# A change to a kernel

A Trainium2 kernel in raw Bass. Each change is traced through the code before it is run; then its result is given, and at the end why.

## The inputs

From the reference program:

~~~python
kernel_name = 'mk_pixart_seq_d1_seqx_r4_4d4d7d'
~~~

The reference program's inputs, by name, type and shape:

~~~text
x: float32 [4, 1024, 256]
cond_1024: float32 [4, 256]
ctx_768: float32 [4, 77, 192]
L0_xcond_ln1_w: float32 [256]
L0_xcond_ln1_b: float32 [256]
L0_xcond_g1_w: float32 [256, 256]
L0_xcond_g1_b: float32 [256]
L0_xcond_b1_w: float32 [256, 256]
L0_xcond_b1_b: float32 [256]
L0_xcond_ln2_w: float32 [256]
L0_xcond_ln2_b: float32 [256]
L0_xcond_g2_w: float32 [256, 256]
L0_xcond_g2_b: float32 [256]
L0_xcond_b2_w: float32 [256, 256]
L0_xcond_b2_b: float32 [256]
L0_xcond_sa_wq: float32 [256, 1024]
L0_xcond_sa_wkv: float32 [256, 2048]
L0_xcond_sa_wo: float32 [1024, 256]
L0_xcond_sa_bo: float32 [256]
L0_xcond_ca_lnc_w: float32 [192]
L0_xcond_ca_lnc_b: float32 [192]
L0_xcond_ca_wq: float32 [256, 1024]
L0_xcond_ca_wkv: float32 [192, 2048]
L0_xcond_ca_wo: float32 [1024, 256]
L0_xcond_ca_bo: float32 [256]
L0_xcond_ff_w1: float32 [256, 1024]
L0_xcond_ff_b1: float32 [1024]
L0_xcond_ff_w2: float32 [1024, 256]
L0_xcond_ff_b2: float32 [256]
~~~

## The kernel

This version passes the check below. Parts that the changes do not touch are left out, as marked.

~~~python
from contextlib import ExitStack
import numpy as np
import concourse.bass as bass
from concourse import mybir
F32 = mybir.dt.float32
F16 = mybir.dt.float16
ALU = mybir.AluOpType
ACT = mybir.ActivationFunctionType
AX_X = mybir.AxisListType.X
P = 128
B, N, D = 4, 1024, 256
M, DC = 77, 192
H, DH = 16, 64
MID = H * DH
HID = 4 * D
PAIRS = H // 2
TT = N // P
KD = D // P
KM = MID // P
HALF = N // 2
DH2 = 2 * DH
EPS = 1e-5
WS = 64.0
MS = 64.0
# ... lines 25 to 28 left out
def prepare(nc, tag, consts, x_src, cond, norm, weights, xT_hi, xT_lo, context=None):
    lnw, lnb, gw, gb, bw, bb = norm
    with ExitStack() as ctx:
        def sb(name, shape, dt=F32):
            return ctx.enter_context(nc.sbuf_tensor(f"{tag}_{name}", shape, dt))
        sems = []
        ctx.callback(clear_semaphores, nc, sems)
        def sem(name):
            sems.append(nc.alloc_semaphore(f"{tag}_{name}"))
            return sems[-1]
# ... lines 39 to 55 left out
        shift = sb("shift", [P, B, TT])
        ps_gate = ctx.enter_context(nc.psum_tensor(f"{tag}_gate", [P, 2, KD, B], F32))
        ps_t = [ctx.enter_context(nc.psum_tensor(f"{tag}_t{i}", [P, HALF], F32)) for i in range(4)]
# ... lines 59 to 61 left out
        s_x = [sem(f"s_x{b}") for b in range(B)]
# ... lines 63 to 284 left out
def split_product(pe, out, k_tiles, lhs, rhs, lhs_at, rhs_at, start=True, stop=True):
    terms = [(k, a, b) for k in k_tiles for a, b in ((0, 0), (1, 0), (0, 1))]
    for i, (k, a, b) in enumerate(terms):
        ins = pe.matmul(out, lhs[a][lhs_at(k)], rhs[b][rhs_at(k)], start=(start and i == 0),
                        stop=(stop and i == len(terms) - 1))
    return ins
# ... lines 291 to 293 left out
        ts = slice(t * P, (t + 1) * P)
# ... lines 295 to 307 left out
def self_attention(nc, consts, x_src, x_dst, bo, xT, wq, wk, wv, wo):
    NK = N // P
    G = B * PAIRS
    ropeC, ropeS, ones32 = consts["ropeC"], consts["ropeS"], consts["ones32"]
# ... lines 312 to 314 left out
    with ExitStack() as ctx:
        def sb(name, shape, dt=F32):
            return ctx.enter_context(nc.sbuf_tensor(f"sa_{name}", shape, dt))
        def ps(name, shape):
            return ctx.enter_context(nc.psum_tensor(f"sa_{name}", shape, F32))
        def sem(name):
            return ctx.enter_context(nc.semaphore(f"sa_{name}"))
# ... lines 322 to 324 left out
        raw = sb("raw", [P, 2, N])
        swp = sb("swp", [P, 2, N])
        v_pair = sb("v_pair", [P, NK, P])
        probs = sb("probs", [P, 2, 2, N])
        acc = sb("acc", [P, 2, N])
        rise = sb("rise", [P, N])
        o_pair = sb("o_pair", [P, N])
        sums = sb("sums", [P, HALF])
        few = sb("few", [P, 16])
        inv = sb("inv", [P, N])
        o_hi = sb("o_hi", [P, PAIRS, N], F16)
        o_lo = sb("o_lo", [P, PAIRS, N], F16)
        xr = sb("xr", [P, TT, D])
        bo_row = sb("bo_row", [P, 1, D])
        ident = sb("ident", [P, P])
        mx = sb("mx", [P, 2, 2 * TT])
        m_rows = sb("m_rows", [2 * TT, P], F16)
        m_line = sb("m_line", [P, N], F16)
        m_ones = sb("m_ones", [P, P], F16)
        ps_s = [ps(f"ps_s{i}", [P, N]) for i in range(2)]
        ps_o = ps("ps_o", [P, N])
        ps_t = ps("ps_t", [P, N])
        turn = [ps_t[:, 0:HALF], ps_t[:, HALF:N]]
        s_init = sem("s_init")
        s_bo = sem("s_bo")
        s_x = sem("s_x")
        s_xb = sem("s_xb")
        s_kq = [sem("s_k"), sem("s_q")]
        s_kq_r = [sem("s_k_r"), sem("s_q_r")]
        s_swap = [sem("s_swapk"), sem("s_swapq")]
        s_mul = [sem("s_mulk"), sem("s_mulq")]
        s_rot = [sem("s_rotk"), sem("s_rotq")]
# ... lines 357 to 366 left out
        s_mt_r = sem("s_mt_r")
        s_line = sem("s_line")
        s_st = sem("s_st")
        s_p = sem("s_p")
        s_acc = [sem("s_acc0"), sem("s_acc1")]
        s_pv = sem("s_pv")
        s_oev = sem("s_oev")
        s_sum = sem("s_sum")
        s_sum_r = sem("s_sum_r")
# ... lines 376 to 379 left out
        s_div = sem("s_div")
        s_ohi = sem("s_ohi")
        s_ot = sem("s_ot")
        s_y = sem("s_y")
        s_yr = sem("s_yr")
        s_out = sem("s_out")
        block = ctx.enter_context(nc.Block())
        scratch = nc.dram_tensor("sa_scratch", (4, HALF), F32, kind="Internal").ap()
        x_v = x_src.rearrange("b (t p) d -> b p t d", p=P)
        y_v = x_dst.rearrange("b (t p) d -> b p t d", p=P)
        def half(c):
            return slice(c * HALF, (c + 1) * HALF)
        def rows(x):
            return slice(DH * x, DH * x + DH)
# ... lines 394 to 409 left out
        def y_bank(b, t):
            if b < B - 1:
                return turn[0 if t in (2, 6) else 1][:, 0:D]
            places = [ps_s[0][:, 0:D], ps_s[0][:, HALF:HALF + D], ps_s[1][:, 0:D], ps_s[1][:, HALF:HALF + D],
                      turn[0][:, 0:D], turn[1][:, 0:D], ps_o[:, 0:D], ps_o[:, HALF:HALF + D]]
            return places[t]
# ... lines 416 to 422 left out
        def _(sp):
# ... lines 424 to 427 left out
            def line(j):
                sp.wait_ge(s_mt_r, j + 1)
                for x in range(2):
                    sp.dma_start(m_line[DH * x:DH * x + 1, :], m_rows[TT * x:TT * x + TT, :]).then_inc(s_line, 16)
            def gather_sums(g):
                sp.wait_ge(s_sum_r, g + 1)
                for n in range(4):
                    sp.dma_start(few[32 * n:32 * n + 32, :], sums[32 * n:32 * n + 1, :]).then_inc(s_few, 16)
            def spread_inverses(g):
                sp.wait_ge(s_rec, g + 1)
                if g >= 1:
                    sp.wait_ge(s_inv, 64 * g)
                sp.dma_start(scratch.rearrange("n (i k) -> (n i) k", k=16), few[:]).then_inc(s_scr, 16)
                sp.wait_ge(s_scr, 16 * (g + 1))
                for c in range(2):
                    for x in range(2):
                        sp.dma_start(inv[rows(x), half(c)],
                                     scratch[2 * c + x].partition_broadcast(DH)).then_inc(s_inv, 16)
# ... lines 446 to 481 left out
        def _(pool):
# ... lines 483 to 493 left out
        def _(pe):
            def project(j, i, c):
                b, pair = j // PAIRS, j % PAIRS
                cols = slice(pair * P, (pair + 1) * P)
                split_product(pe, projected(j, i, c), range(KD), (wk, wq)[i], xT, lambda k: (slice(None), k, cols),
                              lambda k: (slice(None), b, k, half(c))).then_inc(s_kq[i], 1)
            def project_v(j, c):
                b, pair = j // PAIRS, j % PAIRS
                cols = slice(pair * P, (pair + 1) * P)
                for q in range(4):
                    ks = slice((4 * c + q) * P, (4 * c + q + 1) * P)
                    ins = split_product(pe, v_bank(j, c)[:, q * P:(q + 1) * P], range(KD), xT, wv,
                                        lambda k, ks=ks: (slice(None), b, k, ks),
# ... lines 507 to 519 left out
            def scores(g, kt, c, shifted=True):
# ... lines 521 to 528 left out
                ks, s = slice(kt * P, (kt + 1) * P), g % 3
# ... lines 530 to 535 left out
            def shift(c):
                for x in range(2):
                    ins = pe.matmul(ps_s[c][:, half(x)], m_ones[rows(x), :], m_line[rows(x), half(c)],
                                    start=False, stop=True)
                ins.then_inc(s_st, 1)
            def values(g, kt, c):
                pe.wait_ge(s_p, score_count(g, kt, c))
                if kt == 0 and g >= 1:
                    pe.wait_ge(s_oev, 2 * (g - 1) + c + 1)
                if kt == 0:
                    pe.wait_ge(s_v_r, 2 * g + 1)
                if kt == NK // 2:
                    pe.wait_ge(s_v_r, 2 * g + 2)
                for x in range(2):
                    ins = pe.matmul(ps_o[rows(x), half(c)], v_pair[:, kt, rows(x)],
                                    probs[:, kt % 2, c, half(x)], start=(kt == 0), stop=(kt == NK - 1))
                ins.then_inc(s_pv, 1)
            def totals(g):
                for c in range(2):
                    pe.wait_ge(s_acc[c], (NK - 1) * (g + 1))
                for c in range(2):
                    for x in range(2):
                        n = 2 * c + x
                        ins = pe.matmul(turn[1][32 * n:32 * n + 32, :], ones32[:, 0:32], acc[:, c, half(x)],
                                        start=True, stop=True)
                ins.then_inc(s_sum, 1)
            def output(b, t, ks, start, stop):
                ts = slice(t * P, (t + 1) * P)
                return split_product(pe, y_bank(b, t), ks, (o_hi, o_lo), wo, lambda k: (slice(None), k, ts),
                                     lambda k: (slice(None), k, slice(None)), start, stop)
# ... lines 566 to 677 left out
        def _(act):
# ... lines 679 to 705 left out
            def evacuate_o(g, c):
                act.wait_ge(s_pv, 2 * NK * (g + 1) - 1 + c)
                if g >= 1:
                    act.wait_ge(s_ot, 2 * (g - 1) + c + 1)
                act.activation(o_pair[:, half(c)], ps_o[:, half(c)], ACT.Copy).then_inc(s_oev, 1)
            def evacuate_sums(g):
                act.wait_ge(s_sum, g + 1)
                if g >= 1:
                    act.wait_ge(s_few, 64 * g)
                act.activation(sums[:], turn[1], ACT.Copy).then_inc(s_sum_r, 1)
# ... lines 716 to 766 left out
        def _(dve):
# ... lines 768 to 782 left out
            def maxima(j, t):
                dve.wait_ge(s_base, TT * j + t + 1)
                for x in range(2):
                    at = x * TT + t
# ... lines 787 to 800 left out
            def reciprocals(g):
                dve.wait_ge(s_few, 64 * (g + 1))
                dve.reciprocal(few[:], few[:]).then_inc(s_rec, 1)
            def divide(g, c):
                cs = half(c)
                dve.wait_ge(s_inv, 64 * (g + 1))
                dve.wait_ge(s_oev, 2 * g + c + 1)
                dve.tensor_tensor(o_pair[:, cs], o_pair[:, cs], inv[:, cs], ALU.mult).then_inc(s_div, 1)
# ... lines 809 to 815 left out
            def residual(b, t):
                dve.wait_ge(s_y, TT * b + t + 1)
                dve.scalar_tensor_tensor(out=xr[:, t, :], in0=y_bank(b, t), scalar=1.0 / WS, in1=xr[:, t, :],
                                         op0=ALU.mult, op1=ALU.add).then_inc(s_yr, 1)
# ... lines 820 to 881 left out
def project_context(nc, consts, cT, wk, wv, hi, lo, v_all):
    ropeC, ropeS = consts["ropeC"], consts["ropeS"]
    PH = PAIRS // 2
    with ExitStack() as ctx:
        def sb(name, shape, dt=F32):
            return ctx.enter_context(nc.sbuf_tensor(f"cv_{name}", shape, dt))
        sems = []
        ctx.callback(clear_semaphores, nc, sems)
        def sem(name):
            sems.append(nc.alloc_semaphore(f"cv_{name}"))
            return sems[-1]
        raw = sb("raw", [P, PAIRS, B, M])
        swp = sb("swp", [P, PAIRS, B, M])
# ... lines 895 to 900 left out
        s_swap = [sem(f"s_swap{n}") for n in range(2)]
        s_cos = sem("s_cos")
        s_sin = sem("s_sin")
        s_rot = sem("s_rot")
# ... lines 905 to 907 left out
        def half(n):
            return slice(n * PH, (n + 1) * PH)
        @block.sync
        def _(sp):
            for n in range(2):
                sp.wait_ge(s_k_r, PH * (n + 1))
                sp.dma_start(swp[0:P:2, half(n)], raw[1:P:2, half(n)]).then_inc(s_swap[n], 16)
                sp.dma_start(swp[1:P:2, half(n)], raw[0:P:2, half(n)]).then_inc(s_swap[n], 16)
            for n in range(2):
                sp.wait_ge(s_swap[n], 32)
        @block.tensor
        def _(pe):
            for pair in range(PAIRS):
                split_product(pe, banks[pair][:, 0:B * M].rearrange("p (b m) -> p b m", m=M), range(KD), wk, cT,
                              lambda k: (slice(None), k, slice(pair * P, (pair + 1) * P)),
                              lambda k: (slice(None), slice(None), k, slice(0, M))).then_inc(s_k_w, 1)
            for n in range(2 * B):
                b, cs = n // 2, slice(n % 2 * HALF, (n % 2 + 1) * HALF)
                pe.wait_ge(s_k_r, n + 1)
                split_product(pe, banks[n][0:M, :], range(KD), cT, wv, lambda k: (slice(None), b, k, slice(0, M)),
                              lambda k: (slice(None), k, cs)).then_inc(s_v_w, 1)
        @block.scalar
        def _(act):
            for pair in range(PAIRS):
                act.wait_ge(s_k_w, pair + 1)
                act.activation(raw[:, pair], banks[pair][:, 0:B * M].rearrange("p (b m) -> p b m", m=M), ACT.Copy,
                               scale=1.0 / WS).then_inc(s_k_r, 1)
            for n in range(2 * B):
                act.wait_ge(s_v_w, n + 1)
                act.activation(v_all[:, n // 2, n % 2 * HALF:(n % 2 + 1) * HALF], banks[n][0:M, :], ACT.Copy,
                               scale=1.0 / WS).then_inc(s_v_r, 1)
                if n in (1, 5):
                    i = n // 4
                    act.wait_ge(s_rot, i + 1)
                    act.activation(hi[:, half(i)], rot[:, half(i)], ACT.Copy).then_inc(s_hi, 1)
        @block.vector
        def _(dve):
            def rows(buffer, n):
                return buffer[:, half(n)].rearrange("p a b m -> p (a b) m")
            def table(rope):
                return rope[:, 0:M].rearrange("p (a m) -> p a m", a=1).broadcast_to([P, PH * B, M])
            for n in range(2):
                dve.wait_ge(s_k_r, PH * (n + 1))
                dve.tensor_tensor(rows(rot, n), rows(raw, n), table(ropeC), ALU.mult).then_inc(s_cos, 1)
            for n in range(2):
                dve.wait_ge(s_swap[n], 32)
                dve.tensor_tensor(rows(swp, n), rows(swp, n), table(ropeS), ALU.mult).then_inc(s_sin, 1)
                dve.wait_ge(s_cos, n + 1)
                dve.wait_ge(s_sin, n + 1)
                dve.tensor_tensor(rows(rot, n), rows(rot, n), rows(swp, n), ALU.add).then_inc(s_rot, 1)
# ... lines 958 to 960 left out
def cross_attention(nc, consts, x_src, x_dst, bo, xT, k_hi, k_lo, v_all, wq, wo):
    G = B * PAIRS
    ropeC, ropeS, ones32 = consts["ropeC"], consts["ropeS"], consts["ones32"]
    with ExitStack() as ctx:
        def sb(name, shape, dt=F32):
            return ctx.enter_context(nc.sbuf_tensor(f"ca_{name}", shape, dt))
        def ps(name, shape):
            return ctx.enter_context(nc.psum_tensor(f"ca_{name}", shape, F32))
        def sem(name):
            return ctx.enter_context(nc.semaphore(f"ca_{name}"))
# ... lines 971 to 990 stand in the diff
        ps_t = ps("ps_t", [P, N])
# ... lines 992 to 1002 stand in the diff
        s_lo = sem("s_lo")
        s_base = sem("s_base")
        s_max = sem("s_max")
        s_mt = sem("s_mt")
        s_mt_r = sem("s_mt_r")
        s_line = sem("s_line")
        s_st = sem("s_st")
        s_p = sem("s_p")
        s_pv = sem("s_pv")
        s_oev = sem("s_oev")
        s_sum = sem("s_sum")
        s_sum_r = sem("s_sum_r")
        s_few = sem("s_few")
        s_rec = sem("s_rec")
        s_scr = sem("s_scr")
        s_inv = sem("s_inv")
        s_div = sem("s_div")
        s_ohi = sem("s_ohi")
# ... lines 1021 to 1027 stand in the diff
        y_v = x_dst.rearrange("b (t p) d -> b p t d", p=P)
        def half(c):
# ... lines 1030 to 1053 stand in the diff
                    sp.wait_ge(s_scr, 16 * g)
                sp.dma_start(few[:], sums[0:P:32, :]).then_inc(s_few, 16)
            def spread_inverses(g):
                sp.wait_ge(s_rec, g + 1)
                if g >= 1:
                    sp.wait_ge(s_inv, 32 * g)
                    sp.wait_ge(s_div, g)
                sp.dma_start(scratch.rearrange("n (i k) -> (n i) k", k=16), few[:]).then_inc(s_scr, 16)
                sp.wait_ge(s_scr, 16 * (g + 1))
# ... lines 1063 to 1111 stand in the diff
                b, pair = j // PAIRS, j % PAIRS
                cols = slice(pair * P, (pair + 1) * P)
                split_product(pe, turn[c], range(KD), wq, xT, lambda k: (slice(None), k, cols),
                              lambda k: (slice(None), b, k, half(c))).then_inc(s_q, 1)
            def bases(g):
                b, pair = g // PAIRS, g % PAIRS
                for t in range(TT):
                    at = t // 4 * HALF + t % 4 * M
                    for x in range(2):
                        ins = pe.matmul(ps_s[:, x, at:at + M],
                                        hi[rows(x), g % 3, t * P:(t + 1) * P], k_hi[rows(x), pair, b, :],
                                        start=True, stop=True)
                ins.then_inc(s_base, 1)
            def scores(g):
                b, pair, s = g // PAIRS, g % PAIRS, g % 3
                for c in range(2):
                    for n, (k, q) in enumerate(((k_hi, hi), (k_lo, hi), (k_hi, lo))):
# ... lines 1129 to 1140 stand in the diff
                    pe.wait_ge(s_p, 2 * g + c + 1)
                    if g >= 1:
# ... lines 1143 to 1161 stand in the diff
                    if j >= 1:
                        pe.wait_ge(s_q_r, 2 * (j - 1) + c + 1)
                    project(j, c)
            pe.wait_ge(s_init, 3)
            pe.wait_ge(s_bo, 32)
            for g in range(G):
                pe.wait_ge(s_hi, g + 1)
# ... lines 1169 to 1231 stand in the diff
                act.wait_ge(s_q, 2 * j + c + 1)
                if j >= 2:
                    act.wait_ge(s_lo, j - 1)
                act.activation(raw[:, j % 2, half(c)], turn[c], ACT.Copy, scale=1.0 / WS).then_inc(s_q_r, 1)
            def high(j):
                act.wait_ge(s_rot, j + 1)
                act.activation(hi[:, j % 3, :], raw[:, j % 2, :], ACT.Copy).then_inc(s_hi, 1)
            def row(g):
# ... lines 1240 to 1256 stand in the diff
                    act.wait_ge(s_few, 16 * g)
# ... lines 1258 to 1264 stand in the diff
            high(0)
            high(1)
# ... lines 1267 to 1285 stand in the diff
            evacuate_o(G - 1, 0)
            evacuate_o(G - 1, 1)
            evacuate_sums(G - 1)
            high_output(G - 2)
            high_output(G - 1)
# ... lines 1291 to 1301 stand in the diff
            def maxima(g):
                dve.wait_ge(s_base, g + 1)
                banks = ps_s.rearrange("p c (x n) -> p (c x) n", x=2)[:, :, 0:4 * M]
                dve.reduce_max(mx[:, g % 2, :], banks.rearrange("p a (t m) -> p a t m", m=M), AX_X).then_inc(s_max, 1)
            def reciprocals(g):
                dve.wait_ge(s_few, 16 * (g + 1))
                dve.reciprocal(few[:], few[:]).then_inc(s_rec, 1)
# ... lines 1309 to 1328 stand in the diff
            low(0)
            for g in range(G):
                maxima(g)
                if g + 1 < G:
                    low(g + 1)
                if g >= 3:
# ... lines 1335 to 1357 stand in the diff
            return ctx.enter_context(nc.sbuf_tensor(f"{tag}_{name}", shape, dt))
        def sem(name):
            return ctx.enter_context(nc.semaphore(f"{tag}_{name}"))
        hid = sb("hid", [P, 2, N])
        h_hi = sb("h_hi", [P, KM, N], F16)
        h_lo = sb("h_lo", [P, KM, N], F16)
        xr = sb("xr", [P, 2, TT, D])
        b1_col = sb("b1_col", [P, KM])
        b2_row = sb("b2_row", [P, 1, D])
        ps_h = [ctx.enter_context(nc.psum_tensor(f"{tag}_ps_h{i}", [P, N], F32)) for i in range(2)]
        ps_y = [ctx.enter_context(nc.psum_tensor(f"{tag}_ps_y{i}", [P, HALF], F32)) for i in range(4)]
        s_b = sem("s_b")
        s_x = [sem("s_x0"), sem("s_x1")]
        s_xb = sem("s_xb")
# ... lines 1372 to 1375 left out
        s_y = sem("s_y")
        s_yr = sem("s_yr")
        s_out = sem("s_out")
        block = ctx.enter_context(nc.Block())
        x_v = x_src.rearrange("b (t p) d -> b p t d", p=P)
        y_v = x_dst.rearrange("b (t p) d -> b p t d", p=P)
        @block.sync
        def _(sp):
# ... lines 1384 to 1386 left out
            sp.dma_start(xr[:, 0], x_v[0]).then_inc(s_x[0], 16)
            for b in range(B):
                if b + 1 < B:
                    if b >= 1:
                        sp.wait_ge(s_out, 16 * b)
                    sp.dma_start(xr[:, 1 - b % 2], x_v[b + 1]).then_inc(s_x[1 - b % 2], 16)
                sp.wait_ge(s_yr, 1 + TT * b + TT)
                sp.dma_start(y_v[b], xr[:, b % 2]).then_inc(s_out, 16)
            sp.wait_ge(s_out, 16 * B)
        @block.tensor
        def _(pe):
            with pe.Fori(0, B) as b:
                for m in range(KM):
                    n = KM * b + m
                    if m >= 2:
                        pe.wait_ge(s_g, 1 + n - 1)
                    else:
                        pe.wait_ge(s_g, 1 + KM * b)
                    for c in range(2):
                        cs, ms = slice(c * HALF, (c + 1) * HALF), slice(m * P, (m + 1) * P)
                        ins = split_product(pe, ps_h[m % 2][:, cs], range(KD), w1, xT, lambda k, ms=ms: (slice(None), k, ms),
                                            lambda k, cs=cs: (slice(None), b, k, cs))
                    ins.then_inc(s_h, 1)
                pe.wait_ge(s_yr, 1 + TT * b)
                output_projection(pe, h_hi, h_lo, w2, [t[:, 0:D] for t in ps_y], s_y, s_yr, b, s_lo, 1)
        @block.scalar
        def _(act):
            act.sem_inc(s_g, 1)
            act.wait_ge(s_b, 32)
            with act.Fori(0, B) as b:
                for m in range(KM):
                    act.wait_ge(s_h, KM * b + m + 1)
                    if m >= 2:
                        act.wait_ge(s_lo, 1 + KM * b + m - 1)
                    act.activation(hid[:, m % 2, :], ps_h[m % 2][:, :], ACT.Gelu, bias=b1_col[:, m:m + 1],
                                   scale=1.0 / WS).then_inc(s_g, 1)
        @block.vector
        def _(dve):
            dve.sem_inc(s_yr, 1)
            dve.sem_inc(s_lo, 1)
            dve.wait_ge(s_b, 32)
            with dve.Fori(0, B // 2) as bb:
                for par in range(2):
                    b = bb * 2 + par
                    dve.wait_ge(s_x[par], 16 * bb + 16)
                    dve.tensor_tensor(xr[:, par], xr[:, par], b2_row[:].broadcast_to([P, TT, D]),
                                      ALU.add).then_inc(s_xb, 1)
                    for m in range(KM):
                        n = KM * b + m + 1
# ... lines 1436 to 1440 left out
                    dve.wait_ge(s_xb, b + 1)
                    for t in range(TT):
                        dve.wait_ge(s_y, TT * b + t + 1)
                        dve.scalar_tensor_tensor(out=xr[:, par, t, :], in0=ps_y[t % 4][:, 0:D], scalar=1.0 / WS,
                                                 in1=xr[:, par, t, :], op0=ALU.mult, op1=ALU.add).then_inc(s_yr, 1)
def load_constants(nc, consts, cosines, sines):
    with ExitStack() as ctx:
        ident = ctx.enter_context(nc.sbuf_tensor("const_ident", [P, P], F32))
        s_load = ctx.enter_context(nc.semaphore("const_load"))
        s_made = ctx.enter_context(nc.semaphore("const_made"))
        block = ctx.enter_context(nc.Block())
        @block.sync
        def _(sp):
            sp.dma_start(ident[:], consts["identity"]).then_inc(s_load, 16)
            sp.dma_start(consts["ropeC"][:], cosines).then_inc(s_load, 16)
            sp.dma_start(consts["ropeS"][:], sines).then_inc(s_load, 16)
            sp.wait_ge(s_load, 48)
        @block.vector
        def _(dve):
            dve.memset(consts["ones32"][:], 1.0).then_inc(s_made, 1)
            dve.wait_ge(s_load, 48)
            dve.tensor_copy(consts["ident16"][:], ident[:]).then_inc(s_made, 1)
def program(nc, a, identity, cosines, sines, out):
    with ExitStack() as top:
        def keep(name, shape, dt=F32):
            return top.enter_context(nc.sbuf_tensor(name, shape, dt))
        consts = {"identity": identity, "ident16": keep("ident16", [P, P], F16),
                  "ropeC": keep("ropeC", [P, N]), "ropeS": keep("ropeS", [P, N]), "ones32": keep("ones32", [P, DH])}
        x1 = nc.dram_tensor("x_after_self", (B, N, D), F32, kind="Internal").ap()
        x2 = nc.dram_tensor("x_after_cross", (B, N, D), F32, kind="Internal").ap()
        xT = (keep("xT_hi", [P, B, KD, N], F16), keep("xT_lo", [P, B, KD, N], F16))
# ... lines 1472 to 1478 left out
            return [(src[k * P:(k + n) * P, :].rearrange("(k p) n -> p k n", p=P),
                     hi[:, k:k + n, :].rearrange("p k n -> p (k n)"), lo[:, k:k + n, :].rearrange("p k n -> p (k n)"))
                    for k in range(0, rows // P, n)]
        def split_pair(ctx, name, k, width):
            return tuple(ctx.enter_context(nc.sbuf_tensor(f"{name}_{part}", [P, k, width], F16)) for part in ("hi", "lo"))
# ... lines 1484 to 1492 stand in the diff
                if tag == "sa":
# ... lines 1494 to 1506 stand in the diff
            w2 = split_pair(ctx, "w2", KM, D)
            pieces = units(a["ff_w1"], w1, HID) + units(a["ff_w2"], w2, D)
            prepare(nc, "ffp", consts, x2, a["cond_1024"], norm2, pieces, *xT)
            feed_forward(nc, "ff", x2, out, a["ff_b1"], a["ff_b2"], xT, w1, w2)
def rope_tables():
    inv = (np.float32(1.0) / np.float32(10000.0) ** (np.arange(0, DH, 2, dtype=np.float32) / np.float32(DH)))
    ang = inv.astype(np.float32)[:, None] * np.arange(N, dtype=np.float32)[None, :]
    rows = np.arange(P) % DH // 2
    sign = np.where(np.arange(P) % 2 == 0, -1.0, 1.0).astype(np.float32)[:, None]
    return np.cos(ang)[rows].astype(np.float32), (np.sin(ang)[rows] * sign).astype(np.float32)
def kernel(**inputs):
# ... lines 1518 to 1525 left out
    out = nc.dram_tensor("out_x", (B, N, D), F32, kind="ExternalOutput").ap()
# ... lines 1527 to 1530 left out
~~~

## The check

Each version is built for the chip and then run in the instruction-level simulator with its race detector on. The run must end, and the outputs must be finite and agree with the reference within bounds. A version can fail by a data race, a semaphore race, a deadlock, NaN or inf, wrong values, a read of memory that it has not written, or a refusal by the build. The simulator fills memory that was never written with NaN and refuses most reads of bytes that still belong to an earlier tile. The race detector takes semaphore waits and drains, with what follows from them, as order. Queue order serves between TensorE's matmuls and transposes, except in the row-tile case below; on another engine it does not order a compute instruction's write after an earlier compute instruction's read, whatever the distance. It also counts as data races, when nothing orders them, two engines on one PSUM bank and 32-partition quadrant, reads included; two matmuls from different row tiles of one tiling mode into one bank and quadrant; and two Pool instructions in which different Q7 cores both read or both write the same 16 partitions, the cores being counted from each operand's start partition. A wait on an engine's compute instruction covers its earlier compute instructions. Most reads of SBUF or PSUM bytes last written under another tensor's name are refused, padding included.

## Change 1, to the kernel above

~~~diff
--- before.py
+++ after.py
@@ -971,20 +971,20 @@
         hi = sb("hi", [P, 3, N], F16)
         lo = sb("lo", [P, 3, N], F16)
         raw = sb("raw", [P, 2, N])
-        swp = sb("swp", [P, 2, N])
-        probs = sb("probs", [M, 2, 2, N])
-        o_pair = sb("o_pair", [P, 2, N])
+        swp = sb("swp", [P, N])
+        probs = sb("probs", [M, 2, N])
+        o_pair = sb("o_pair", [P, 3, N])
         sums = sb("sums", [P, HALF])
         few = sb("few", [P, 16])
         inv = sb("inv", [P, N])
-        o_hi = sb("o_hi", [P, PAIRS, N], F16)
-        o_lo = sb("o_lo", [P, PAIRS, N], F16)
+        o_hi = sb("o_hi", [P, 2 * PAIRS, N], F16)
+        o_lo = sb("o_lo", [P, 2 * PAIRS, N], F16)
         xr = sb("xr", [P, TT, D])
         bo_row = sb("bo_row", [P, 1, D])
         ident = sb("ident", [P, P])
         mx = sb("mx", [P, 2, 2 * TT])
         m_rows = sb("m_rows", [2 * TT, P], F16)
-        m_line = sb("m_line", [P, N], F16)
+        m_line = sb("m_line", [P, HALF], F16)
         m_ones = sb("m_ones", [P, P], F16)
         ps_s = ps("ps_s", [P, 2, N])
         ps_o = ps("ps_o", [P, N])
@@ -992,11 +992,12 @@
         turn = [ps_t[:, 0:HALF], ps_t[:, HALF:N]]
         s_init = sem("s_init")
         s_bo = sem("s_bo")
-        s_x = sem("s_x")
+        s_x_first = sem("s_x_first")
+        s_x = [sem(f"s_x{n}") for n in range(2)]
         s_xb = sem("s_xb")
         s_q = sem("s_q")
         s_q_r = sem("s_q_r")
-        s_swap = [sem(f"s_swap{n}") for n in range(2)]
+        s_swap = sem("s_swap")
         s_mul = sem("s_mul")
         s_rot = sem("s_rot")
         s_hi = sem("s_hi")
@@ -1021,7 +1022,7 @@
         s_ot = sem("s_ot")
         s_y = sem("s_y")
         s_yr = sem("s_yr")
-        s_out = sem("s_out")
+        s_out = [sem(f"s_out{n}") for n in range(2)]
         block = ctx.enter_context(nc.Block())
         scratch = nc.dram_tensor("ca_scratch", (4, HALF), F32, kind="Internal").ap()
         x_v = x_src.rearrange("b (t p) d -> b p t d", p=P)
@@ -1030,24 +1031,25 @@
             return slice(c * HALF, (c + 1) * HALF)
         def rows(x):
             return slice(DH * x, DH * x + DH)
-        def output_batch(g):
-            return g // PAIRS - 1 if PAIRS <= g < G and g % PAIRS == 2 else None
-        def y_bank(b, t):
-            if b < B - 1:
-                return turn[t % 2][:, 0:D]
+        def output_tile(g):
+            return g - PAIRS - 3 if PAIRS + 3 <= g < PAIRS + 3 + TT * (B - 1) else None
+        def y_bank(n):
+            if n < TT * (B - 1):
+                return ps_s[:, 1, 0:D] if output_tile(G) < n and n % 2 == G % 2 else turn[1][:, D:2 * D]
+            t = n % TT
             return (ps_s[:, t // 2, t % 2 * HALF:t % 2 * HALF + D] if t < 4 else turn[t - 4][:, 0:D] if t < 6 else
                     ps_o[:, (t - 6) * HALF:(t - 6) * HALF + D])
         @block.sync
         def _(sp):
             def swap(j):
                 sp.wait_ge(s_q_r, 2 * j + 2)
-                if j >= 2:
-                    sp.wait_ge(s_rot, j - 1)
-                sp.dma_start(swp[0:P:2, j % 2, :], raw[1:P:2, j % 2, :]).then_inc(s_swap[j % 2], 16)
-                sp.dma_start(swp[1:P:2, j % 2, :], raw[0:P:2, j % 2, :]).then_inc(s_swap[j % 2], 16)
+                if j >= 1:
+                    sp.wait_ge(s_rot, j)
+                sp.dma_start(swp[0:P:2, :], raw[1:P:2, j % 2, :]).then_inc(s_swap, 16)
+                sp.dma_start(swp[1:P:2, :], raw[0:P:2, j % 2, :]).then_inc(s_swap, 16)
             def line(j):
                 sp.wait_ge(s_mt_r, j + 1)
-                sp.dma_start(m_line[0:P:DH, :], m_rows[:]).then_inc(s_line, 16)
+                sp.dma_start(m_line[0:P:32, :], m_rows[:]).then_inc(s_line, 16)
             def gather_sums(g):
                 sp.wait_ge(s_sum_r, g + 1)
                 if g >= 1:
@@ -1063,49 +1065,58 @@
                 for x in range(2):
                     sp.dma_start(inv[rows(x), :], scratch[2 * x:2 * x + 2].rearrange("a k -> (a k)")
                                  .partition_broadcast(DH)).then_inc(s_inv, 16)
+            def store(n):
+                sp.wait_ge(s_yr, n + 1)
+                sp.dma_start(y_v[n // TT][:, n % TT, :], xr[:, n % TT, :]).then_inc(s_out[n % 2], 16)
+            def load(n):
+                sp.wait_ge(s_out[n % 2], 16 * ((n - TT) // 2 + 1))
+                if n >= TT + 2:
+                    sp.wait_ge(s_xb, 2 + n - TT - 1)
+                sp.dma_start(xr[:, n % TT, :], x_v[n // TT][:, n % TT, :]).then_inc(s_x[n % 2], 16)
             sp.dma_start(bo_row[:, 0, :], bo.partition_broadcast(P)).then_inc(s_bo, 16)
             sp.dma_start(ident[:], consts["identity"]).then_inc(s_bo, 16)
-            sp.dma_start(xr[:], x_v[0]).then_inc(s_x, 16)
+            sp.dma_start(xr[:], x_v[0]).then_inc(s_x_first, 16)
             swap(0)
             swap(1)
-            for g in range(G + 3):
-                if g == G:
-                    gather_sums(G - 2)
-                if g == G + 1:
-                    gather_sums(G - 1)
-                if 2 <= g < G:
-                    gather_sums(g - 2)
+            for g in range(G):
                 if g + 2 < G:
                     swap(g + 2)
-                if g < G:
-                    line(g)
-                if 2 <= g < G + 2:
+                line(g)
+                n = output_tile(g - 1)
+                if n is not None:
+                    if n >= 2:
+                        load(n - 2 + TT)
+                    store(n)
+                if g >= 2:
                     spread_inverses(g - 2)
-                if g >= 1 and output_batch(g - 1) is not None:
-                    b = output_batch(g - 1)
-                    sp.wait_ge(s_yr, TT * (b + 1))
-                    sp.dma_start(y_v[b], xr[:]).then_inc(s_out, 16)
-                if g >= 2 and output_batch(g - 2) is not None:
-                    b = output_batch(g - 2)
-                    sp.wait_ge(s_out, 16 * (b + 1))
-                    sp.dma_start(xr[:], x_v[b + 1]).then_inc(s_x, 16)
-            for t in range(TT):
-                sp.wait_ge(s_yr, TT * (B - 1) + t + 1)
-                sp.dma_start(y_v[B - 1][:, t, :], xr[:, t, :]).then_inc(s_out, 16)
-            sp.wait_ge(s_out, 16 * (B - 1 + TT))
+                if g >= 1:
+                    gather_sums(g - 1)
+            spread_inverses(G - 2)
+            gather_sums(G - 1)
+            spread_inverses(G - 1)
+            for n in range(output_tile(G - 1), TT * (B - 1)):
+                load(n - 2 + TT)
+                store(n)
+            for n in range(TT * (B - 1) - 2, TT * (B - 1)):
+                load(n + TT)
+            for n in range(TT * (B - 1), TT * B):
+                store(n)
             for n in range(2):
-                sp.wait_ge(s_swap[n], 16 * G)
+                sp.wait_ge(s_out[n], 16 * TT * B // 2)
+            sp.wait_ge(s_swap, 32 * G)
             sp.wait_ge(s_line, 16 * G)
             sp.wait_ge(s_inv, 32 * G)
         @block.gpsimd
         def _(pool):
             pool.wait_ge(s_bo, 32)
-            for b in range(B):
-                pool.wait_ge(s_x, 16 * (b + 1))
-                for h in range(2):
-                    hs = slice(TT // 2 * h, TT // 2 * (h + 1))
-                    pool.tensor_tensor(xr[:, hs, :], xr[:, hs, :], bo_row[:].broadcast_to([P, TT // 2, D]),
-                                       ALU.add).then_inc(s_xb, 1)
+            pool.wait_ge(s_x_first, 16)
+            for h in range(2):
+                hs = slice(TT // 2 * h, TT // 2 * (h + 1))
+                pool.tensor_tensor(xr[:, hs, :], xr[:, hs, :], bo_row[:].broadcast_to([P, TT // 2, D]),
+                                   ALU.add).then_inc(s_xb, 1)
+            for n in range(TT, TT * B):
+                pool.wait_ge(s_x[n % 2], 16 * ((n - TT) // 2 + 1))
+                pool.tensor_tensor(xr[:, n % TT, :], xr[:, n % TT, :], bo_row[:, 0, :], ALU.add).then_inc(s_xb, 1)
         @block.tensor
         def _(pe):
             def project(j, c):
@@ -1129,12 +1140,13 @@
                         for x in range(2):
                             pe.matmul(ps_s[0:M, c, half(x)], k[rows(x), pair, b, :], q[rows(x), s, half(c)],
                                       start=(n == 0), stop=False)
-            def shift(g):
-                for c in range(2):
-                    for x in range(2):
-                        ins = pe.matmul(ps_s[0:M, c, half(x)], m_ones[rows(x), 0:M], m_line[rows(x), half(c)],
+            def shift():
+                for x in range(2):
+                    for c in range(2):
+                        quarter = slice(32 * (2 * x + c), 32 * (2 * x + c) + 32)
+                        ins = pe.matmul(ps_s[0:M, c, half(x)], m_ones[quarter, 0:M], m_line[quarter, :],
                                         start=False, stop=True)
-                    ins.then_inc(s_st, 1)
+                ins.then_inc(s_st, 1)
             def values(g):
                 b, pair = g // PAIRS, g % PAIRS
                 for c in range(2):
@@ -1143,19 +1155,20 @@
                         pe.wait_ge(s_oev, 2 * (g - 1) + c + 1)
                     for x in range(2):
                         at = pair * P + DH * x
-                        ins = pe.matmul(ps_o[rows(x), half(c)], v_all[:, b, at:at + DH], probs[:, g % 2, c, half(x)],
+                        ins = pe.matmul(ps_o[rows(x), half(c)], v_all[:, b, at:at + DH], probs[:, c, half(x)],
                                         start=True, stop=True)
                     ins.then_inc(s_pv, 1)
             def totals(g):
                 for c in range(2):
                     for x in range(2):
                         n = 2 * x + c
-                        ins = pe.matmul(turn[0][32 * n:32 * n + 32, :], ones32[0:M, 0:32], probs[:, g % 2, c, half(x)],
+                        ins = pe.matmul(turn[0][32 * n:32 * n + 32, :], ones32[0:M, 0:32], probs[:, c, half(x)],
                                         start=True, stop=True)
                 ins.then_inc(s_sum, 1)
-            def output(b, t, ks, start, stop):
-                ts = slice(t * P, (t + 1) * P)
-                return split_product(pe, y_bank(b, t), ks, (o_hi, o_lo), wo, lambda k: (slice(None), k, ts),
+            def output(n, ks, start, stop):
+                ts = slice(n % TT * P, n % TT * P + P)
+                return split_product(pe, y_bank(n), ks, (o_hi, o_lo), wo,
+                                     lambda k: (slice(None), (n // TT * PAIRS + k) % (2 * PAIRS), ts),
                                      lambda k: (slice(None), k, slice(None)), start, stop)
             for j in range(3):
                 for c in range(2):
@@ -1169,63 +1182,49 @@
                 if g >= 1:
                     pe.wait_ge(s_p, 2 * g)
                 bases(g)
-                if g + 3 < G:
-                    if g == 0:
-                        pe.wait_ge(s_q_r, 2 * 2 + 1)
-                    if g >= 2:
-                        pe.wait_ge(s_sum_r, g - 1)
-                    if output_batch(g - 1) is not None:
-                        pe.wait_ge(s_yr, TT * (output_batch(g - 1) + 1))
-                    project(g + 3, 0)
+                if g >= 1:
+                    values(g - 1)
                 pe.wait_ge(s_max, g + 1)
                 pe.wait_ge(s_q_r, 2 * min(g + 3, G))
-                if output_batch(g - 1) is not None:
-                    pe.wait_ge(s_yr, TT * (output_batch(g - 1) + 1))
                 pe.transpose(turn[1][0:2 * TT, 0:P], mx[:, g % 2, :], ident[:, :]).then_inc(s_mt, 1)
+                n = output_tile(g)
+                if n is not None:
+                    pe.wait_ge(s_ot, PAIRS * (n // TT + 1))
+                    pe.wait_ge(s_yr, n)
+                    output(n, range(KM), True, True).then_inc(s_y, 1)
                 pe.wait_ge(s_lo, g + 1)
                 scores(g)
                 if g >= 1:
-                    values(g - 1)
+                    totals(g - 1)
                 pe.wait_ge(s_line, 16 * (g + 1))
-                shift(g)
-                if g >= 1:
-                    if g + 3 < G:
-                        pe.wait_ge(s_q_r, 2 * (g + 3) + 1)
-                    elif g >= 2:
-                        pe.wait_ge(s_sum_r, g - 1)
-                    totals(g - 1)
+                shift()
+                if g >= 1:
+                    pe.wait_ge(s_sum_r, g)
                 if g + 3 < G:
+                    project(g + 3, 0)
                     pe.wait_ge(s_mt_r, g + 1)
+                    if n is not None:
+                        pe.wait_ge(s_yr, n + 1)
                     project(g + 3, 1)
-                if output_batch(g) is not None:
-                    b = output_batch(g)
-                    pe.wait_ge(s_ot, PAIRS * (b + 1))
-                    for t in range(TT):
-                        if t == 0:
-                            pe.wait_ge(s_sum_r, g)
-                        elif t == 1:
-                            pe.wait_ge(s_q_r, 2 * (g + 3) + 2 if g + 3 < G else 2 * G)
-                        else:
-                            pe.wait_ge(s_yr, TT * b + t - 1)
-                        output(b, t, range(KM), True, True).then_inc(s_y, 1)
-            values(G - 1)
-            pe.wait_ge(s_sum_r, G - 1)
-            totals(G - 1)
-            most = KM - 3
+            for n in range(output_tile(G), TT * (B - 1)):
+                pe.wait_ge(s_yr, n)
+                if n == output_tile(G) + 1:
+                    values(G - 1)
+                    totals(G - 1)
+                output(n, range(KM), True, True).then_inc(s_y, 1)
+            most, first = KM - 3, TT * (B - 1)
             pe.wait_ge(s_ot, G - 3)
             for t in (0, 1, 2, 3, 5, 4, 6, 7):
-                if t == 0:
-                    pe.wait_ge(s_p, 2 * G)
-                if t == 5:
-                    pe.wait_ge(s_mt_r, G)
+                if t == 2:
+                    pe.wait_ge(s_yr, first)
                 if t == 4:
                     pe.wait_ge(s_sum_r, G)
                 if t == 6:
                     pe.wait_ge(s_oev, 2 * G)
-                output(B - 1, t, range(most), True, False)
+                output(first + t, range(most), True, False)
             pe.wait_ge(s_ot, G)
             for t in range(TT):
-                output(B - 1, t, range(most, KM), False, True).then_inc(s_y, 1)
+                output(first + t, range(most, KM), False, True).then_inc(s_y, 1)
         @block.scalar
         def _(act):
             def evacuate_q(j, c):
@@ -1240,17 +1239,17 @@
                 act.wait_ge(s_mt, g + 1)
                 act.activation(m_rows[:], turn[1][0:2 * TT, 0:P], ACT.Copy, scale=-1.0 / MS).then_inc(s_mt_r, 1)
             def exponentials(g, c):
-                act.wait_ge(s_st, 2 * g + c + 1)
-                if g >= 2:
-                    act.wait_ge(s_pv, 2 * (g - 2) + c + 1)
-                    act.wait_ge(s_sum, g - 1)
-                act.activation(probs[:, g % 2, c, :], ps_s[0:M, c, :], ACT.Exp,
+                act.wait_ge(s_st, g + 1)
+                if g >= 1:
+                    act.wait_ge(s_pv, 2 * (g - 1) + c + 1)
+                    act.wait_ge(s_sum, g)
+                act.activation(probs[:, c, :], ps_s[0:M, c, :], ACT.Exp,
                                scale=float(DH) ** -0.5).then_inc(s_p, 1)
             def evacuate_o(g, c):
                 act.wait_ge(s_pv, 2 * g + c + 1)
-                if g >= 2:
-                    act.wait_ge(s_ot, g - 1)
-                act.activation(o_pair[:, g % 2, half(c)], ps_o[:, half(c)], ACT.Copy).then_inc(s_oev, 1)
+                if g >= 3:
+                    act.wait_ge(s_ot, g - 2)
+                act.activation(o_pair[:, g % 3, half(c)], ps_o[:, half(c)], ACT.Copy).then_inc(s_oev, 1)
             def evacuate_sums(g):
                 act.wait_ge(s_sum, g + 1)
                 if g >= 1:
@@ -1258,7 +1257,7 @@
                 act.activation(sums[:], turn[0], ACT.Copy).then_inc(s_sum_r, 1)
             def high_output(g):
                 act.wait_ge(s_div, g + 1)
-                act.activation(o_hi[:, g % PAIRS, :], o_pair[:, g % 2, :], ACT.Copy).then_inc(s_ohi, 1)
+                act.activation(o_hi[:, g % (2 * PAIRS), :], o_pair[:, g % 3, :], ACT.Copy).then_inc(s_ohi, 1)
             for j in range(2):
                 for c in range(2):
                     evacuate_q(j, c)
@@ -1267,19 +1266,20 @@
             for c in range(2):
                 evacuate_q(2, c)
             for g in range(G):
+                if g >= 1:
+                    evacuate_o(g - 1, 0)
                 row(g)
-                if g + 3 < G:
-                    evacuate_q(g + 3, 0)
+                if g >= 1:
+                    evacuate_o(g - 1, 1)
                 if g >= 3:
                     high_output(g - 3)
+                if g >= 1:
+                    evacuate_sums(g - 1)
                 for c in range(2):
                     exponentials(g, c)
-                if g >= 1:
-                    evacuate_o(g - 1, 0)
-                    evacuate_o(g - 1, 1)
-                    evacuate_sums(g - 1)
                 if g + 3 < G:
-                    evacuate_q(g + 3, 1)
+                    for c in range(2):
+                        evacuate_q(g + 3, c)
                 if g + 2 < G:
                     high(g + 2)
             high_output(G - 3)
@@ -1291,11 +1291,11 @@
         @block.vector
         def _(dve):
             def turned(j):
-                dve.wait_ge(s_swap[j % 2], 32 * (j // 2 + 1))
+                dve.wait_ge(s_swap, 32 * (j + 1))
                 dve.tensor_tensor(raw[:, j % 2, :], raw[:, j % 2, :], ropeC[:, :], ALU.mult).then_inc(s_mul, 1)
-                dve.tensor_tensor(swp[:, j % 2, :], swp[:, j % 2, :], ropeS[:, :], ALU.mult).then_inc(s_mul, 1)
+                dve.tensor_tensor(swp[:, :], swp[:, :], ropeS[:, :], ALU.mult).then_inc(s_mul, 1)
                 dve.wait_ge(s_mul, 2 * (j + 1))
-                dve.tensor_tensor(raw[:, j % 2, :], raw[:, j % 2, :], swp[:, j % 2, :], ALU.add).then_inc(s_rot, 1)
+                dve.tensor_tensor(raw[:, j % 2, :], raw[:, j % 2, :], swp[:, :], ALU.add).then_inc(s_rot, 1)
             def low(j):
                 dve.wait_ge(s_hi, j + 1)
                 dve.tensor_tensor(lo[:, j % 3, :], raw[:, j % 2, :], hi[:, j % 3, :], ALU.subtract).then_inc(s_lo, 1)
@@ -1309,20 +1309,22 @@
             def divide(g):
                 dve.wait_ge(s_inv, 32 * (g + 1))
                 dve.wait_ge(s_oev, 2 * g + 2)
-                dve.tensor_tensor(o_pair[:, g % 2, :], o_pair[:, g % 2, :], inv[:], ALU.mult).then_inc(s_div, 1)
+                dve.tensor_tensor(o_pair[:, g % 3, :], o_pair[:, g % 3, :], inv[:], ALU.mult).then_inc(s_div, 1)
             def low_output(g):
                 dve.wait_ge(s_ohi, g + 1)
-                dve.tensor_tensor(o_lo[:, g % PAIRS, :], o_pair[:, g % 2, :], o_hi[:, g % PAIRS, :],
+                dve.tensor_tensor(o_lo[:, g % (2 * PAIRS), :], o_pair[:, g % 3, :], o_hi[:, g % (2 * PAIRS), :],
                                   ALU.subtract).then_inc(s_ot, 1)
-            def residual(b, t):
-                dve.wait_ge(s_y, TT * b + t + 1)
-                dve.scalar_tensor_tensor(out=xr[:, t, :], in0=y_bank(b, t), scalar=1.0 / WS, in1=xr[:, t, :],
+            def residual(n):
+                t = n % TT
+                dve.wait_ge(s_y, n + 1)
+                dve.wait_ge(s_xb, 2 if n < TT else 2 + n - TT + 1)
+                dve.scalar_tensor_tensor(out=xr[:, t, :], in0=y_bank(n), scalar=1.0 / WS, in1=xr[:, t, :],
                                          op0=ALU.mult, op1=ALU.add).then_inc(s_yr, 1)
             dve.memset(m_line[:], 0.0).then_inc(s_init, 1)
             dve.memset(m_ones[:], 0.0).then_inc(s_init, 1)
             dve.wait_ge(s_init, 2)
-            for x in range(2):
-                ins = dve.memset(m_ones[DH * x:DH * x + 1, :], MS)
+            for r in range(0, P, 32):
+                ins = dve.memset(m_ones[r:r + 1, :], MS)
             ins.then_inc(s_init, 1)
             turned(0)
             turned(1)
@@ -1335,23 +1337,25 @@
                     divide(g - 3)
                 if g >= 2:
                     reciprocals(g - 2)
+                if g >= 3:
+                    low_output(g - 3)
+                if output_tile(g) is not None:
+                    residual(output_tile(g))
                 if g + 2 < G:
                     turned(g + 2)
-                if g >= 3:
-                    low_output(g - 3)
-                if output_batch(g) is not None:
-                    b = output_batch(g)
-                    dve.wait_ge(s_xb, 2 * (b + 1))
-                    for t in range(TT):
-                        residual(b, t)
-            for g in range(G - 3, G):
-                divide(g)
-                low_output(g)
-                if g < G - 1:
-                    reciprocals(g + 1)
-            dve.wait_ge(s_xb, 2 * B)
-            for t in range(TT):
-                residual(B - 1, t)
+            residual(output_tile(G))
+            divide(G - 3)
+            reciprocals(G - 2)
+            low_output(G - 3)
+            residual(output_tile(G) + 1)
+            residual(output_tile(G) + 2)
+            divide(G - 2)
+            reciprocals(G - 1)
+            low_output(G - 2)
+            divide(G - 1)
+            low_output(G - 1)
+            for n in range(TT * (B - 1), TT * B):
+                residual(n)
 def feed_forward(nc, tag, x_src, x_dst, b1, b2, xT, w1, w2):
     with ExitStack() as ctx:
         def sb(name, shape, dt=F32):
@@ -1484,9 +1488,12 @@
         norm1 = [a[n] for n in ("ln1_w", "ln1_b", "g1_w", "g1_b", "b1_w", "b1_b")]
         norm2 = [a[n] for n in ("ln2_w", "ln2_b", "g2_w", "g2_b", "b2_w", "b2_b")]
         for tag, src in (("sa", a["x"]), ("ca", x1)):
-            with ExitStack() as ctx:
+            with ExitStack() as ctx, ExitStack() as early:
                 wq, wo = split_pair(ctx, f"{tag}_wq", KD, MID), split_pair(ctx, f"{tag}_wo", KM, D)
-                wk, wv = (split_pair(ctx, f"{tag}_{n}", KD, MID) for n in ("wk", "wv"))
+                if tag == "ca":
+                    k_hi, k_lo = (ctx.enter_context(nc.sbuf_tensor(n, [P, PAIRS, B, M], F16)) for n in ("k_hi", "k_lo"))
+                    v_all = ctx.enter_context(nc.sbuf_tensor("v_all", [M, B, MID], F32))
+                wk, wv = (split_pair(early, f"{tag}_{n}", KD, MID) for n in ("wk", "wv"))
                 wkv = a[f"{tag}_wkv"]
                 pieces = units(a[f"{tag}_wq"], wq, MID) + units(wkv[:, 0:MID], wk, MID)
                 pieces += units(wkv[:, MID:2 * MID], wv, MID) + units(a[f"{tag}_wo"], wo, D)
@@ -1494,13 +1501,12 @@
                     prepare(nc, "sap", consts, src, a["cond_1024"], norm1, pieces, *xT)
                     self_attention(nc, consts, src, x1, a["sa_bo"], xT, wq, wk, wv, wo)
                 else:
-                    cT = tuple(ctx.enter_context(nc.sbuf_tensor(f"cT_{part}", [P, B, KD, M], F16))
+                    cT = tuple(early.enter_context(nc.sbuf_tensor(f"cT_{part}", [P, B, KD, M], F16))
                                for part in ("hi", "lo"))
                     prepare(nc, "cap", consts, src, a["cond_1024"], norm1, pieces, *xT,
                             context=(a["ctx_768"], a["ca_lnc_w"], a["ca_lnc_b"], *cT))
-                    k_hi, k_lo = (ctx.enter_context(nc.sbuf_tensor(n, [P, PAIRS, B, M], F16)) for n in ("k_hi", "k_lo"))
-                    v_all = ctx.enter_context(nc.sbuf_tensor("v_all", [M, B, MID], F32))
                     project_context(nc, consts, cT, wk, wv, k_hi, k_lo, v_all)
+                    early.close()
                     cross_attention(nc, consts, src, x2, a["ca_bo"], xT, k_hi, k_lo, v_all, wq, wo)
         with ExitStack() as ctx:
             w1 = split_pair(ctx, "w1", KD, HID)
~~~

### Trace

1. Hunks in order, all in `cross_attention` but the last two.
- Buffers: `swp` and `probs` lose their double slot; `o_pair` gets 3 slots; `o_hi`/`o_lo` get 16 slots; `m_line` becomes [128, 512].
- Semaphores: `s_x_first`, two `s_x`, one `s_swap`, two `s_out`.
- `output_tile(g)` = g − 11 for 11 ≤ g < 35; `y_bank(n)` is `turn[1][:, 256:512]`, or `ps_s[:, 1, 0:256]` for one tile.
- SP: `swap`, `line` into `m_line[0:P:32]`, per-tile `store`/`load`.
- Pool: per-tile bias add.
- PE: `shift` on four 32-row quarters with one `s_st` increment; `values`, `totals`, `project` and `output` are reordered.
- ACT: reordered, new waits.
- DVE: per-tile `residual`, four `m_ones` rows, new tail.
- `program`: `wk`, `wv`, `cT` freed by `early.close()`.

2. Constants: G = 32, TT = 8. PSUM: `ps_s[:, c, half(x)]` is bank 2c + x of its four; `turn[0]` and `turn[1]` are one bank each.

3. `line`: `m_rows` is [16, 128] and the destination is 4 partitions × 512, 2048 elements on each side. In `maxima` the `(c x)` split indexes `bases`' `ps_s[:, x, t // 4 * HALF ...]`, so row = 8·head + 4·half + t % 4. Quarter q = 2·head + half takes rows 4q..4q+3. This matches `quarter = 32 * (2 * x + c)`. The memsets put MS in rows 0, 32, 64 and 96, all quadrant starts, and the rest is zero.

4. `shift` order is (x, c) = (0,0), (0,1), (1,0), (1,1): row tiles 0, 32, 64, 96 into banks 0, 2, 1, 3. No two share a bank. The neighbours before them are `scores`, with 64-row tiles: tile `rows(x)` writes banks 2c + x, a different tiling mode, so the same-mode rule does not name that pair. `totals` lies between them for g ≥ 1. The later writer is `bases(g+1)`, behind `s_p ≥ 2(g+1)`. One increment on the last matmul is sound: the Trainium skill, "TensorE: Matmul & The Clock Gate", states that matmuls start and end in program order. `exponentials` waits on `s_st ≥ g + 1`, which agrees.

5. Bank `turn[1]` in trip g = 11 (n = 0). PE issues the transpose into `[0:16, 0:128]` with `s_mt` = 12. It then waits `s_ot ≥ 8` and `s_yr ≥ 0`, and issues `output(0, ...)` into `turn[1][:, 256:512]` on all 128 partitions. ACT `row(11)` waits `s_mt ≥ 12` and reads `turn[1][0:16, 0:128]`, quadrant 0 of the same bank. Is that read ordered before the output matmuls? The Trainium skill, "PSUM — Partial Sum Buffer", states that a different address in the same bank and quadrant still collides.

6. The candidate closers are `s_ot ≥ 8` and `s_yr ≥ n`. `s_ot` reaches 8 at `low_output(7)`, in DVE trip g = 10. It waited `s_ohi ≥ 8`, from `high_output(7)` in ACT trip 10, which follows `row(10)` but precedes `row(11)`. `s_yr ≥ 0` is empty. `pe.wait_ge(s_mt_r, g + 1)` stands only before `project(g + 3, 1)`, after `output`. The earlier PE waits `s_max ≥ 12` and `s_q_r ≥ 28` precede the transpose, and `row(11)` depends on the transpose, so they cannot cover it. The unprinted line 1169 region is shown in context and holds only `s_hi` and `s_p` waits. The ACT read of `row(11)` and the PE write of `output(0)` are unordered on one bank and quadrant.

7. Middle trip g = 20 (n = 9). The waits are `s_ot ≥ 16` (`low_output(15)`, DVE trip 18) and `s_yr ≥ 9` (`residual(8)`, DVE trip 19). Neither follows `row(20)`. The same pair recurs in every trip from 11 to 31.

8. A second pair on that bank: `residual(n)` on DVE reads `turn[1][:, 256:512]`, while ACT `row(g)` reads quadrant 0. `residual(0)` comes after `low_output(8)` in DVE trip 11, which waits `s_ohi ≥ 9`. That is `high_output(8)`, issued after `row(11)` on ACT, and a wait covers earlier instructions. This one is closed. The transpose of trip g against `residual(n−1)`: PE trip g−1 waited `s_yr ≥ n` before `project(g+2, 1)`. For late trips `s_max ≥ g + 1` covers it, since `maxima(g)` follows `residual` in DVE order.

9. Is there a deadlock before trip 11? Trip 0: SP `swap(1)` waits `s_rot ≥ 1` from `turned(0)`, which needs only `s_swap ≥ 32`. `swap(2)` waits `s_q_r ≥ 6` and `s_rot ≥ 2`. ACT `evacuate_q(2, c)` waits `s_lo ≥ 1` from `low(0)`, which is met. `line(0)` waits on `row(0)`, the transpose and `maxima(0)`, none of which need SP later. `shift` then runs.

10. Trip g = 2. ACT `evacuate_sums(1)` waits `s_few ≥ 16` from `gather_sums(0)`, in SP trip 1. `reciprocals(0)` in DVE trip 2 needs the same, and `spread_inverses(0)` in SP trip 2 follows. `gather_sums(1)` waits `s_scr ≥ 16`, which is met on the same queue. Trip 3: `divide(0)` waits `s_inv ≥ 32`, met in SP trip 2. `spread_inverses(1)` waits `s_div ≥ 1`, met in DVE trip 3. `swap(5)` waits `s_rot ≥ 5` from `turned(4)`, in DVE trip 2. No cycle forms.

11. `probs` single slot: `exponentials(g)` waits `s_pv ≥ 2(g−1)+c+1` and `s_sum ≥ g`, covering `values(g−1)` and `totals(g−1)`. `totals(g−1)` writes `turn[0]` after `s_q_r ≥ 2·min(g+3, G)`, which covers `evacuate_q(g+2, 0)`. `project(g+3, 0)` waits `s_sum_r ≥ g`. `m_line` rewrite: `line(g)` follows `row(g)`, then transpose g, which completes after `shift` of trip g−1. `m_rows` rewrite by `row(g)`: PE waited `s_line ≥ 16g` before that `shift`. All four are covered.

12. `swp`: `swap(j)` waits `s_rot ≥ j`. The two DMAs of each swap share `s_swap`, and the next pair is issued only after `turned(j)` has consumed 32(j+1), so the count is unambiguous. `load(n)` waits `s_xb ≥ n − 7`, the bias add of tile n−2, which keeps one DMA in flight per `s_x`. `store(n)` follows `load(n+6)`, which waited for `store(n−2)`. These all start after trip 11.

13. Space per partition: `o_hi`/`o_lo` +32 KiB, `o_pair` +4, `swp` −4, `probs` −8, `m_line` −1, net +23 KiB. Freed by `early.close()`: `wk` and `wv` at 16 KiB, plus `cT` at 2 × 4 × 2 × 77 × 2 = 2464 B. Net growth is about 4.6 KiB. `early` tensors are allocated after `k_hi`, `k_lo` and `v_all` and close first, so the release order is stack-like. The new buffers are written under their own names before reading: `m_line` by memset, `swp` by both DMAs, `probs` by `exponentials`.

14. Weighing. The certain fault is step 6: PE `output(0)` and ACT `row(11)` touch bank `turn[1]`, quadrant 0, with no wait between them, on every schedule from trip 11. A build refusal for space is possible but small. A report on the `scores`/`shift` tiling change would fall in the same class. The forecast is a PSUM bank data race.

Verdict before the run: it fails with a data race (chance of passing: 6 in 100).

### Result

The version failed with a data race.

~~~text
PsumBankConflict: PSUM bank conflict (core 0): Activation READ(ca_ps_t) and the earlier PE WRITE(ca_ps_t) both use PSUM bank 7, partitions 0-31, and nothing orders them: the earlier instruction is PE instruction #10276 and engine Activation is only synchronized with PE instructions through #10256.
Prior Instruction I-22254 :  PE Matmult out=[dt.float32@ca_ps_t_set+768:[[1024, 128], [1, 256]]] in=[dt.float16@ca_wo_hi_set+1536:[[2048, 128], [1, 256]], dt.float16@ca_o_lo_set+6144:[[16384, 128], [1, 128]]] start_tensor_calc=False stop_tensor_calc=False tile_size=(128, 128) tile_position=(0, 0) 
Current Instruction I-24695 : ACT Activation wait:S[ca_s_mt]>=12 out=[dt.float16@ca_m_rows_set:[[128, 16], [1, 128]]] in=[dt.float32@ca_ps_t_set+512:[[1024, 16], [1, 128]], 0, -0.015625, 0] func=ActivationFunctionType.Copy  update:S[ca_s_mt_r]++1
~~~

## Trying a fix

Steps 5 and 6 found this pair: `row(11)`, which waits only `s_mt ≥ 12`, reads bank 7, partitions 0-31. The prior PE instruction #10276 belongs to `output(0)`; Activation is synchronized only through #10256. `output` needs its own `s_mt_r ≥ g + 1` wait.

~~~diff
--- before.py
+++ after.py
@@ -1190,4 +1190,5 @@
                 n = output_tile(g)
                 if n is not None:
+                    pe.wait_ge(s_mt_r, g + 1)
                     pe.wait_ge(s_ot, PAIRS * (n // TT + 1))
                     pe.wait_ge(s_yr, n)
~~~

The wait puts the read by `row(g)` before every `output` matmul of trips 11 to 31, and thus before `residual` too. `row(g)` needs `values(g - 1)` and transpose g, both already issued, so no cycle forms. No count or buffer changes. The tail writes follow `row(31)` through trip 31. What remains is a second fault, in the `load`/`store` counts, the 16 output slots or the tail banks; each recounts as covered. Chance of passing: 86 in 100.

The patched version passed the check.

The run confirms that the `s_mt_r` wait closes the reported conflict and that the printed check finds no second fault; the patched version was not run on a chip. The patch cures the fault. It keeps `output` from running while ACT does `row(g)`, and that overlap was the fault itself. The try names only part of what `row(g)` needs: `evacuate_o(g - 1, 0)` stands in front of it on ACT and also waits `s_ot ≥ g - 3`, which `low_output(g - 4)` gives in DVE trip g - 1, before that trip's `residual`. No cycle comes from that wait either. The later `pe.wait_ge(s_mt_r, g + 1)` before `project(g + 3, 1)` now adds no order in trips 11 to 28, and may stay.

## Why change 1 failed

Two engines may not use one PSUM bank and quadrant at the same time, so disjoint columns give no cover: the check states this. Before the change, output ran after `project(g + 3, 1)`, behind `pe.wait_ge(s_mt_r, g + 1)`; the change moved `output` in front of that wait.

A chip can be harmed wherever the two accesses overlap in time: the Trainium skill, "PSUM — Partial Sum Buffer", states that such overlap raises `PSUM_COLLISION` and that colliding readers mostly get wrong data.

The trace in hindsight. Steps 5 and 6 decided it. Step 6 says the line 1169 region "holds only `s_hi` and `s_p` waits"; it also holds `s_max`, `s_q_r`, `s_ot`, `s_yr` and more, and it is printed in the diff. The finding stands, since none of those waits in front of `output` covers `row(11)`. Step 1's account of `y_bank` holds only for tiles 0 to 23; tiles 24 to 31 use eight places in `ps_s`, both halves of `turn` and `ps_o`. Step 9 puts `swap(1)` in trip 0 and gives only its `s_rot` wait; it stands before the loop and also waits `s_q_r ≥ 4`, which needs nothing later from SP. Step 12's "These all start after trip 11" is false for `swap`, which starts with `swap(0)` before the loop; it holds for `load` and `store`. Step 12's "`store(n)` follows `load(n+6)`" holds only for n = 2 to 25; the stores of tiles 26 to 31 have no such load, and only the final full-count `s_out` waits follow them. Step 13 gave no total; the build accepted the space. The patched version leaves `shift` and the buffers untouched, so the change of tiling that steps 4 and 14 weigh drew no report in the simulator.

To carry over. When a change moves a matmul output into spare columns of a PSUM bank or to an earlier place in the PE stream, list every ScalarE and VectorE access to that bank and quadrant and find the wait that orders each against the new write; disjoint columns give no protection.
